# A change to a kernel

A Trainium2 kernel in raw Bass. Each change is traced through the code before it is run; then its result is given, and at the end why.

## The inputs

From the reference program:

~~~python
kernel_name = 'mk_seq_postln_d1_jaxref_r8_7c2ab9'
~~~

The reference program's inputs, by name, type and shape:

~~~text
L0_attn_x: float32 [8, 256, 256]
L0_attn_Wq: float32 [256, 256]
L0_attn_Wk: float32 [64, 256]
L0_attn_Wv: float32 [64, 256]
L0_attn_Wo: float32 [256, 256]
L0_ffn_gate_w: float32 [32, 256]
L0_ffn_w11: float32 [32, 128, 256]
L0_ffn_w33: float32 [32, 128, 256]
L0_ffn_w22: float32 [32, 256, 128]
L0_ffn_sw1: float32 [256, 256]
L0_ffn_sw2: float32 [256, 256]
L0_ffn_sw3: float32 [256, 256]
~~~

## The kernel

This version passes the check below. Parts that the changes do not touch are left out, as marked.

~~~python
from contextlib import ExitStack
import concourse.bass as bass
from concourse import mybir
F32 = mybir.dt.float32
F32R = mybir.dt.float32r
BF16 = mybir.dt.bfloat16
I32 = mybir.dt.int32
U32 = mybir.dt.uint32
ALU = mybir.AluOpType
ACT = mybir.ActivationFunctionType
AX = mybir.AxisListType
P = 128
BATCH, SEQ, DIM = 8, 256, 256
TOKENS = BATCH * SEQ
TILES = TOKENS // P
KC = DIM // P
HEADS, GROUPS, HD = 16, 4, 16
REP = HEADS // GROUPS
PAIRS = HEADS // 2
QSCALE = 0.25
EXPERTS, INTER = 32, 128
RGROUPS, TOPG, TOPK = 8, 4, 6
ROUTE_SCALE = 2.5
EPS = 1e-5
ROW = DIM + 2
REGION = P + TOKENS
SLOTS = TOKENS * TOPK // P + EXPERTS
W_CHUNKS = 24
W_CHUNK = EXPERTS * 3 * INTER * KC // W_CHUNKS
FIN_STEPS = 17
NO_ROW = 1 << 20
LN_STEPS = 10
GATE_STEPS = 24
F_STATS = 7
V_BLANK = 2
PACKS_BLANK = V_BLANK + 4
BIG = 3.0e38
VECTOR_COPIES = (0, 2, 3)
UNROLL = 8
PACKED = 4
C_ID, C_TRI, C_IOTA, C_SLOT, C_PACK, C_END = 0, 128, 256, 288, 289, 321
def need(eng, semaphore, value):
    if not isinstance(value, int) or value > 0:
        eng.wait_ge(semaphore, value)
def need_apart(eng, semaphore, value, passed):
    need(eng, semaphore, value)
    if not isinstance(value, int):
        eng.sem_inc(passed, 1)
class Turn:
    def __init__(self, eng, turn, slot=None):
        self.eng, self.turn, self.slot = eng, turn, slot
        self.first = isinstance(turn, int) and turn == 0
        self.counts = {}
    def count(self, ahead, by):
        if (ahead, by) not in self.counts:
            value = by * (self.turn + 1 + ahead)
            self.counts[ahead, by] = value if isinstance(value, int) else self.eng.snap(value)
        return self.counts[ahead, by]
    def exists(self, k, ahead):
        at = self.slot if self.slot is not None else (k if self.first else UNROLL + k)
        return 0 <= at + ahead < SLOTS
    def wait(self, eng, semaphores, k, ahead, by=1, again=0):
        at = k + ahead
        d = at // UNROLL + again
        if d < -1:
            raise ValueError("not held in a register")
        need(eng, semaphores[at % UNROLL], self.count(d, by))
def build(nc, xT, x, wq, wk, wv, wo, bias, consts, gate_w, expert_weights, sw1, sw3, sw2, out):
    ctx, early = ExitStack(), ExitStack()
    with ctx:
        def sb(name, shape, dt=F32, where=ctx):
            return where.enter_context(nc.sbuf_tensor(name, shape, dt))
        def sem(name):
            return ctx.enter_context(nc.semaphore(name))
        def sems(name):
            return [sem(f"{name}{k}") for k in range(UNROLL)]
        def dram(name, shape, dt=F32):
            return nc.dram_tensor(name, shape, dt, kind="Internal").ap()
# ... lines 79 to 133 left out
        before = sb("before", [P, EXPERTS])
# ... lines 135 to 145 left out
        wk_sb = sb("wk_sb", [P, KC, P], F32, early)
        wv_sb = sb("wv_sb", [P, KC, GROUPS * HD], F32, early)
        xt = [sb(f"xt{i}", [P, KC, SEQ], F32, early) for i in range(2)]
# ... lines 149 to 184 left out
        bank = [ctx.enter_context(nc.psum_tensor(f"bank{i}", [P, 512], F32)) for i in range(8)]
        S_BANK, T_BANK, O_BANK, KV_BANK, Q_BANK = bank[0:3], bank[3:5], bank[5], bank[6], bank[7]
# ... lines 187 to 193 left out
        q_projected, q_hi_ready, q_lo_ready = sem("q_projected"), sem("q_hi_ready"), sem("q_lo_ready")
        kv_projected, k_hi_ready, k_lo_ready = sem("kv_projected"), sem("k_hi_ready"), sem("k_lo_ready")
        v_copied = sem("v_copied")
        qk_stored = sem("qk_stored")
# ... lines 198 to 203 left out
        x1t_ready, x1t_copied = sem("x1t_ready"), sem("x1t_copied")
# ... lines 205 to 221 left out
        block = ctx.enter_context(nc.Block())
        LOGITS = KV_BANK[:, SEQ + P:SEQ + P + 2 * EXPERTS]
        RANKS = [KV_BANK[:, SEQ + P + EXPERTS * (2 + t):SEQ + P + EXPERTS * (3 + t)] for t in range(2)]
        SCORES = [S_BANK[0], S_BANK[1], S_BANK[2], S_BANK[1]]
        DOWN = [O_BANK, S_BANK[2]]
        def attention_loop(eng, body):
            body(0, 0, 0, False, False, True)
            body(1, 1, 0, True, False, True)
            with eng.Fori(1, BATCH // 2 - 1) as h:
                body(2 * h, 0, h, True, True, True)
                body(2 * h + 1, 1, h, True, True, True)
            body(BATCH - 2, 0, BATCH // 2 - 1, True, True, True)
            body(BATCH - 1, 1, BATCH // 2 - 1, True, True, False)
        def slot_loop(eng, step):
            for k in range(UNROLL):
                step(k, Turn(eng, 0))
            with eng.Fori(0, (SLOTS // UNROLL - 2) // 2) as i:
                for j in (1, 2):
                    turn = Turn(eng, 2 * i + j)
                    for k in range(UNROLL):
                        step(k, turn)
            for s in range(SLOTS - UNROLL, SLOTS + 2):
                step(s % UNROLL, Turn(eng, s // UNROLL, s))
        def pair_loop(eng, body):
            body(0, 0, 0)
            with eng.Fori(0, (TILES // 2 - 2) // 2) as i:
                body(2 * i + 1, 1, i)
                body(2 * i + 2, 0, i + 1)
            body(TILES // 2 - 1, 1, TILES // 4 - 1)
        @block.sync
        def _(sp):
            def load_xt(b, par):
                need(sp, kv_projected, b - 1)
                sp.dma_start(xt[par][:], xT[:, bass.ds(b * SEQ, SEQ)].rearrange("(c p) t -> p c t", p=P)
                             ).then_inc(xt_loaded[par], 16)
            def load_xn(b, par):
                need(sp, ln_step, LN_STEPS * (b - 2) + 1)
                sp.dma_start(xn[par][:], x[bass.ds(b * SEQ, SEQ), :].rearrange("(t p) d -> p t d", p=P)
                             ).then_inc(xn_loaded[par], 16)
            def pack(b, par, h):
                need_apart(sp, qk_packed[1 - par], 96 * (h + par), passed)
                for c, (q_part, q_ready, k_part, k_ready) in enumerate((
                        (q_hi, q_hi_ready, k_hi, k_hi_ready), (q_lo, q_lo_ready, k_lo, k_lo_ready))):
                    sp.wait_ge(q_ready, b + 1)
                    sp.dma_start(q_scratch[:, c],
                                 q_part[:].rearrange("p m t -> p (m t)").bitcast(F32)).then_inc(qk_stored, 16)
                    sp.wait_ge(k_ready, b + 1)
                    sp.dma_start(k_scratch[:, c], k_part[:].bitcast(F32)).then_inc(qk_stored, 16)
                need_apart(sp, qk_stored, 64 * (b + 1), passed)
                need(sp, scores_ready, 16 * (b - 1))
                for a in range(2):
                    src = q_scratch[:, :, :, SEQ * a:SEQ * a + SEQ].rearrange("i c d t -> (c d) i t")
                    for c1 in range(2):
                        r = 64 * a + 32 * c1
                        sp.dma_start(q_pack[par][r:r + 32].bitcast(F32), src).then_inc(qk_packed[par], 16)
                ksrc = k_scratch.rearrange("g c n t -> (c n) g t")
                if isinstance(b, int) and b < 2:
                    sp.wait_ge(set_up, PACKS_BLANK)
                for a in range(2):
                    sp.dma_start(k_pack[par][64 * a:64 * a + 64, :, a, :].bitcast(F32), ksrc
                                 ).then_inc(qk_packed[par], 16)
            load_xt(0, 0)
            sp.dma_start(wq_sb[:], wq).then_inc(w_loaded, 16)
            pack(0, 0, 0)
            load_xt(1, 1)
            load_xn(0, 0)
            load_xn(1, 1)
            sp.dma_start(wo_sb[:], wo).then_inc(late_w_loaded, 16)
            sp.dma_start(gw_sb[:], gate_w).then_inc(late_w_loaded, 16)
            sp.dma_start(sw1_sb[:], sw1).then_inc(late_w_loaded, 16)
            sp.dma_start(sw3_sb[:], sw3).then_inc(late_w_loaded, 16)
            sp.dma_start(sw2_sb[:], sw2).then_inc(late_w_loaded, 16)
            sp.wait_ge(pool_set_up, 4)
            sp.dma_start(routed[EXPERTS * REGION:EXPERTS * REGION + P, :], empty[:]).then_inc(pads_written, 16)
            def write_pads(b):
                n = EXPERTS // BATCH
                pads = routed[bass.ds(REGION * n * b, REGION * n), :].rearrange("(e r) n -> r e n", r=REGION)[0:P]
                sp.dma_start(pads, empty[:].unsqueeze(1).to_broadcast([P, n, ROW])).then_inc(pads_written, 16)
            def keep_x1(b, par):
                sp.wait_ge(x1t_copied, b + 1)
                sp.dma_start(x_sum[:, bass.ds(2 * b, 2), :], x1[par][:]).then_inc(x1_kept[par], 16)
                sp.dma_start(x1T_all[:, :, bass.ds(b * SEQ, SEQ)], x1T[par][:]).then_inc(x1_kept[par], 16)
            def body(b, par, h, one_behind, two_behind, ahead):
                if ahead:
                    pack(b + 1, 1 - par, h + par)
                if not isinstance(b, int) or b + 2 < BATCH:
                    load_xt(b + 2, par)
                if one_behind:
                    if ahead:
                        load_xn(b + 1, 1 - par)
                    keep_x1(b - 1, 1 - par)
                if isinstance(b, int) and b == 1:
                    for i in range(BATCH):
                        write_pads(i)
            attention_loop(sp, body)
            sp.wait_ge(normed, 2 * BATCH)
            def load_weights(i, k):
                need(sp, late_loaded[k], 16 * i)
                at = bass.ds(W_CHUNK * (2 * i + k), W_CHUNK)
                sp.dma_start(expert_w[:, at], expert_weights[:, at]).then_inc(late_loaded[k], 16)
# ... lines 322 to 327 left out
            with sp.Fori(W_CHUNKS // 4, W_CHUNKS // 2) as i:
                for k in range(2):
                    load_weights(i, k)
            sp.wait_ge(pads_written, 16 * (BATCH + 1))
            sp.wait_ge(scattered, 16 * 2 * TOPK * BATCH)
            sp.wait_ge(fin_step, FIN_STEPS + 3)
            def load_slot(s, k, turn):
                at = sp.value_load(slot_tab[0:1, bass.ds(s, 1)], min_val=0, max_val=EXPERTS * REGION)
                if turn is not None:
                    sp.wait_ge(ey_ready[k], turn)
                sp.dma_start(xg[k][:], routed[bass.ds(at, P), :]).then_inc(xg_loaded[k], 16)
# ... lines 339 to 346 left out
            def load_y(p, par, h):
                for t in range(2):
                    need(sp, y_loaded[2 * par + t], 16 * h)
                    sp.dma_start(rows_y[:, bass.ds(2 * p + t, 1), :].rearrange("p a n -> p (a n)"),
                                 y_view[bass.ds(2 * p + t, 1)].rearrange("a p n -> (a p) n")
                                 ).then_inc(y_loaded[2 * par + t], 16)
# ... lines 353 to 358 left out
                sp.wait_ge(out_stored[k], 16 * TILES // 4)
        @block.tensor
        def _(pe):
            def project_q(b, par, h):
                pe.wait_ge(xt_loaded[par], 16 * (h + 1))
                need(pe, q_lo_ready, b)
                need(pe, x1t_copied, b - 2)
                for m in range(2):
                    for c in range(KC):
                        last = pe.matmul(Q_BANK[:, SEQ * m:SEQ * m + SEQ], wq_sb[:, c, P * m:P * m + P],
                                         xt[par][:, c, :], start=(c == 0), stop=(c == KC - 1))
                last.then_inc(q_projected, 1)
            def project_kv(b, par):
                need(pe, k_lo_ready, b)
                need(pe, gate_exp, b - 2)
                for c in range(KC):
                    pe.matmul(KV_BANK[:, 0:SEQ], wk_sb[:, c, :], xt[par][:, c, :],
                              start=(c == 0), stop=(c == KC - 1))
                for t in range(2):
                    at = SEQ + GROUPS * HD * t
                    for c in range(KC):
                        last = pe.matmul(KV_BANK[:, at:at + GROUPS * HD], xt[par][:, c, P * t:P * t + P],
                                         wv_sb[:, c, :], start=(c == 0), stop=(c == KC - 1))
                last.then_inc(kv_projected, 1)
            def scores(b, par, h, g, u):
                pair, qb = u // 2, u % 2
                unit = 16 * b + 4 * g + u
                if g == 0 and u == 0:
                    pe.wait_ge(qk_packed[par], 96 * (h + 1))
                need(pe, biased, 2 * (unit - (4 if u % 2 == 0 else 2)) + 2)
                n = (qb + 1) * P
                pe.matmul(SCORES[u][:, 0:2 * n], q_pack[par][:, 2 * g + pair, P * qb:P * qb + P],
                          k_pack[par][:, g, :, 0:n], start=True, stop=True).then_inc(scores_ready, 1)
            def turn_probs(b, g, j):
                n = 12 * b + 3 * g + j
                pb = T_BANK[(3 * g + j) % 2]
                if j < 2:
                    pe.wait_ge(probs_ready, 32 * b + 8 * g + 4 * j + 4)
                need(pe, pt_copied, n - 1)
                if j < 2:
                    for r in (2 * j, 2 * j + 1):
                        for qb in range(2):
                            at = SEQ * (r % 2) + P * qb
                            last = pe.transpose(pb[:, at:at + P], probs[g % 2][qb][:, r, 0:P], ident)
                else:
                    for r in range(REP):
                        last = pe.transpose(pb[:, P * r:P * r + P], probs[g % 2][1][:, r, P:2 * P], ident)
                last.then_inc(pt_ready, 1)
            def values(b, par, g):
                pe.wait_ge(pt_copied, 12 * b + 3 * g + 3)
                if g == 0:
                    pe.wait_ge(v_copied, b + 1)
                need(pe, normed, 2 * b + g // 2)
                for kb, pT in ((0, pT0[g % 2]), (1, pT1[g % 2])):
# ... lines 413 to 423 left out
                    last = pe.transpose(O_BANK[:, SEQ + P * qb:SEQ + P * qb + P], l_wide[:, qb, :], ident)
                last.then_inc(l_turned, 1)
            def project_out(b, par):
                pe.wait_ge(normed, 2 * b + 2)
                if isinstance(b, int) and b == 0:
                    pe.wait_ge(late_w_loaded, 16 * 5)
                pe.wait_ge(q_lo_ready, min(b + 3, BATCH) if isinstance(b, int) else b + 3)
                need(pe, x1t_copied, b)
                for t in range(2):
                    for c in range(KC):
                        last = pe.matmul(Q_BANK[:, DIM * t:DIM * t + DIM], attn_T[par][:, c, P * t:P * t + P],
                                         wo_sb[:, c, :], start=(c == 0), stop=(c == KC - 1))
                last.then_inc(wo_done, 1)
            def turn_x1(b, par):
                pe.wait_ge(x1_ready, 2 * b + 2)
                for c in range(KC):
                    for t in range(2):
                        last = pe.transpose(Q_BANK[:, SEQ * c + P * t:SEQ * c + P * t + P],
                                            x1[par][:, t, P * c:P * c + P], ident)
                last.then_inc(x1t_ready, 1)
            def gate(b, par):
                pe.wait_ge(x1t_copied, b + 1)
                need(pe, picks, 2 * b)
                for t in range(2):
                    for c in range(KC):
                        last = pe.matmul(LOGITS[:, EXPERTS * t:EXPERTS * t + EXPERTS], x1T[par][:, c, P * t:P * t + P],
                                         gw_sb[:, c, :], start=(c == 0), stop=(c == KC - 1))
                last.then_inc(logits_ready, 1)
            def ranks(b, par):
                pe.wait_ge(gate_step, GATE_STEPS * b + 22)
                for t in range(2):
                    at = RANKS[t]
                    pe.matmul(at, tri[:], chosen[:, t, :], start=True, stop=False)
                    last = pe.matmul(at, ones_b[:], seen[par][t][:], start=False, stop=True)
                last.then_inc(ranks_ready, 1)
            def body(b, par, h, one_behind, two_behind, ahead):
                o = 1 - par
                for g in range(GROUPS):
                    for u in range(4):
                        if g < GROUPS - 1:
                            scores(b, par, h, g + 1, u)
                        elif ahead:
                            scores(b + 1, o, h + par, 0, u)
                        if u < 3:
                            turn_probs(b, g, u)
                        if (g, u) == (0, 1) and ahead:
                            project_q(b + 1, o, h + par)
                            project_kv(b + 1, o)
                        if g == 3 and u == 1 and one_behind:
                            turn_x1(b - 1, o)
                    if g > 0:
                        values(b, par, g - 1)
                    if g == 0:
                        if one_behind:
                            values(b - 1, o, GROUPS - 1)
                    if g == 1 and one_behind:
                        project_out(b - 1, o)
                    if g == 2 and two_behind:
                        ranks(b - 2, par)
                    if g == 3 and one_behind:
                        gate(b - 1, o)
            pe.wait_ge(w_loaded, 16 * 3)
            project_q(0, 0, 0)
            project_kv(0, 0)
            for u in range(4):
                scores(0, 0, 0, 0, u)
            pe.wait_ge(tables_loaded, 16 * (GROUPS + 1))
            attention_loop(pe, body)
            def shared_up(tb, m):
                n = 512
# ... lines 494 to 502 left out
            def shared_down(tb):
                pe.wait_ge(sh_act, 2 * tb + 2)
                for t in range(4):
                    need(pe, sh_added, 4 * tb + t - 1)
                    for m in range(2):
                        last = pe.matmul(DOWN[t % 2][:, 0:DIM], sh_a[m][:, P * t:P * t + P],
                                         sw2_sb[:, m, :], start=(m == 0), stop=(m == 1))
                    last.then_inc(sh_down, 1)
# ... lines 511 to 524 left out
            shared_up(2, 1)
            pe.wait_ge(picks, 2 * BATCH)
            pe.matmul(LOGITS[:, 0:EXPERTS], ones_b[:], seen[0][0][:], start=True, stop=True).then_inc(counts_ready, 1)
            shared_up(3, 0)
            shared_down(2)
# ... lines 530 to 539 left out
            pe.wait_ge(sh_added, TILES)
            def turn_rows(k, turn, ahead):
                at = (k + ahead) % UNROLL
                turn.wait(pe, xg_loaded, k, ahead, 16)
                for c in range(KC):
                    last = pe.transpose((KV_BANK, Q_BANK)[at % 2][:, P * c:P * c + P],
                                        xg[at][:, P * c:P * c + P], ident)
                last.then_inc(xg_turned[at], 1)
            def gate_up(k, turn, e):
                turn.wait(pe, xg_copied, k, 0)
                for c in range(KC):
                    last = pe.matmul(S_BANK[k % 2][:, 0:2 * INTER], xgT[k % 4][:, c, :],
                                     w13_sb[:, bass.ds(e, 1), c, :].rearrange("p a n -> p (a n)"),
                                     start=(c == 0), stop=(c == KC - 1))
                last.then_inc(gu_ready[k], 1)
            def turn_act(k, turn):
                at = (k - 1) % UNROLL
                turn.wait(pe, e_act, k, -1)
                pe.transpose(T_BANK[at % 2][:, 0:P], ea[at % 2][:], ident).then_inc(ea_turned[at], 1)
            def down(k, turn, e):
                at = (k - 2) % UNROLL
                turn.wait(pe, ea_copied, k, -2)
                if not turn.exists(k, 0):
                    turn.wait(pe, ey_ready, k, -4)
                pe.matmul(DOWN[at % 2][:, 0:DIM], eaT[at % 2][:],
                          w2_sb[:, bass.ds(e, 1), :].rearrange("p a n -> p (a n)"),
                          start=True, stop=True).then_inc(e_down[at], 1)
            def experts_of(word):
                return pe.value_load(packed_tab[0:1, bass.ds(word, 1)], min_val=0, max_val=EXPERTS ** PACKED - 1)
            def expert_in(word, k):
                return pe.snap((word >> (5 * (k % PACKED))) & (EXPERTS - 1), min_val=0, max_val=EXPERTS - 1)
            words = {}
            def step(k, turn):
                first_word = turn.turn * (UNROLL // PACKED)
                if k % PACKED == 0 and turn.exists(k, 0):
                    words[k // PACKED] = experts_of(first_word + k // PACKED)
                if turn.exists(k, 0):
                    gate_up(k, turn, expert_in(words[k // PACKED], k))
                if turn.exists(k, 2):
                    turn_rows(k, turn, 2)
                if turn.exists(k, -2):
                    if k == 0:
                        words[-1] = experts_of(first_word - 1)
                    down(k, turn, expert_in(words[(k - 2) // PACKED], k - 2))
                if turn.exists(k, -1):
                    turn_act(k, turn)
# ... lines 586 to 602 left out
        def _(act):
            act.dma_start(wk_sb[:], wk).then_inc(w_loaded, 16)
            act.dma_start(wv_sb[:], wv).then_inc(w_loaded, 16)
            act.dma_start(cst[:], consts).then_inc(tables_loaded, 16)
            for g in range(GROUPS):
                heads = slice(REP * g, REP * g + REP)
                act.dma_start(bias_sb[:, heads], bias[:, heads]).then_inc(tables_loaded, 16)
            act.preload_act_table_set("natural_log_exp_and_others")
            def split_q(b):
                act.wait_ge(q_projected, b + 1)
                need(act, qk_stored, 64 * b)
                act.activation(q_hi[:].rearrange("p m t -> p (m t)"), Q_BANK[:], ACT.Copy, scale=QSCALE
                               ).then_inc(q_hi_ready, 1)
            def split_kv(b, par):
                act.wait_ge(kv_projected, b + 1)
                act.activation(k_hi[:], KV_BANK[:, 0:SEQ], ACT.Copy).then_inc(k_hi_ready, 1)
                need(act, pv_done, 4 * (b - 1))
                if isinstance(b, int) and b < 2:
                    act.wait_ge(set_up, V_BLANK)
                act.activation(v_sb[par][:, :, :, HD:2 * HD],
                               KV_BANK[:, SEQ:SEQ + P].rearrange("p (t g d) -> p t g d", t=2, g=GROUPS), ACT.Copy
                               ).then_inc(v_copied, 1)
            def exps(b, b_par, g, u):
                pair, qb = u // 2, u % 2
                unit = 16 * b + 4 * g + u
                n = (qb + 1) * P
                if u == 0:
                    need(act, pt_ready, 3 * (4 * b + g - 1))
                for r in range(2):
                    head = REP * (g % 2) + 2 * pair + r
                    act.wait_ge(biased, 2 * unit + r + 1)
                    act.activation(probs[g % 2][qb][:, 2 * pair + r, :], s_neg[u][:, r, 0:n], ACT.Exp,
                                   bias=m_neg[:, u, r:r + 1], scale=-1.0,
                                   accum_out=row_sum[b_par][:, g // 2, qb, head:head + 1]).then_inc(probs_ready, 1)
# ... lines 637 to 645 left out
            def ln_first_root(b):
                act.wait_ge(ln_step, LN_STEPS * b + 6)
                act.activation(small[:, 1, :], small[:, 0, :], ACT.Ln).then_inc(ln_root, 1)
                act.wait_ge(ln_root, 2 * b + 1)
                act.activation(small[:, 2, :], small[:, 1, :], ACT.Exp, scale=-0.5).then_inc(ln_root, 1)
            def copy_x1t(b, par, h):
                act.wait_ge(x1t_ready, b + 1)
                need(act, x1_kept[par], 32 * h)
                act.activation(x1T[par][:].rearrange("p c t -> p (c t)"), Q_BANK[:], ACT.Copy
                               ).then_inc(x1t_copied, 1)
            def gate_exps(b):
                act.wait_ge(logits_ready, b + 1)
                act.activation(e_neg[:].rearrange("p t e -> p (t e)"), LOGITS,
                               ACT.Exp, scale=-1.0).then_inc(gate_exp, 1)
            def copy_x1_rows(b, par, t):
                act.wait_ge(x1_ready, 2 * b + 2)
                need(act, scattered, 16 * 2 * TOPK * b)
                act.activation(rows[:, t, :, 0:DIM], x1[par][:, t, :].unsqueeze(1).to_broadcast([P, TOPK, DIM]),
                               ACT.Copy).then_inc(rows_copied, 1)
            def body(b, par, h, one_behind, two_behind, ahead):
                o = 1 - par
                for g in range(GROUPS):
                    if g == 0 and two_behind:
                        gate_exps(b - 2)
                    for u in range(4):
                        if 0 < u < 3 or (u == 3 and g not in VECTOR_COPIES):
                            copy_pt(b, g, u - 1)
                        if g < GROUPS - 1:
                            exps(b, par, g + 1, u)
                        elif ahead:
                            exps(b + 1, o, 0, u)
                        if (g, u) == (0, 2) and ahead:
                            split_q(b + 1)
                            split_kv(b + 1, o)
                        if g == 2 and u == 2 and one_behind:
                            ln_first_root(b - 1)
                        if g == 3 and u == 1 and one_behind:
                            copy_x1t(b - 1, o, h - 1 + par)
                        if two_behind and (g, u) in ((2, 3), (3, 3)):
                            copy_x1_rows(b - 2, par, g - 2)
            split_q(0)
            split_kv(0, 0)
            for u in range(4):
                exps(0, 0, 0, u)
            attention_loop(act, body)
            def shared_silu(tb, m):
                act.wait_ge(sh_up, 2 * tb + m + 1)
                need(act, sh_act, 2 * tb + m - 1)
                act.activation(sh_g[m][:], S_BANK[m][:], ACT.Silu).then_inc(sh_silu, 1)
# ... lines 695 to 710 left out
            shared_silu(3, 1)
            def copy_rows(k, turn, ahead):
                at = (k + ahead) % UNROLL
                turn.wait(act, xg_turned, k, ahead)
                act.activation(xgT[at % 4][:].rearrange("p c t -> p (c t)"),
                               (KV_BANK, Q_BANK)[at % 2][:, 0:DIM], ACT.Copy).then_inc(xg_copied[at], 1)
            def step(k, turn):
                if k >= UNROLL - 2 and turn.exists(k, 0):
                    turn.wait(act, ey_sent, k, 0, 16, again=-1)
                if turn.exists(k, 0):
                    turn.wait(act, gu_ready, k, 0)
                    act.activation(eg[k % 4][:], S_BANK[k % 2][:, 0:INTER], ACT.Silu).then_inc(e_silu[k], 1)
                if turn.exists(k, -2):
                    at = (k - 2) % UNROLL
                    turn.wait(act, e_down, k, -2)
                    if k >= 2:
                        turn.wait(act, ey_sent, k, -2, 16, again=-1)
                    act.activation(ey[at], DOWN[at % 2][:, 0:DIM], ACT.Copy,
                                   scale=xg[at][:, DIM + 1:DIM + 2]).then_inc(ey_ready[at], 1)
                if turn.exists(k, 2):
                    copy_rows(k, turn, 2)
# ... lines 732 to 744 left out
            def final(p, par, h):
                if not isinstance(p, int) or p > 0:
                    final_apply(p - 1, 1 - par, h - 1 + par)
                act.wait_ge(f_stat, F_STATS * p + F_STATS)
                act.activation(f_small[:, par, 1, :], f_small[:, par, 0, :], ACT.Ln).then_inc(f_root, 1)
                act.wait_ge(f_root, 2 * p + 1)
                act.activation(f_small[:, par, 2, :], f_small[:, par, 1, :], ACT.Exp, scale=-0.5).then_inc(f_root, 1)
# ... lines 752 to 755 left out
        def _(dve):
# ... lines 757 to 763 left out
            dve.memset(one_row[:], 1.0).then_inc(set_up, 1)
            dve.wait_ge(tables_loaded, 16 * (GROUPS + 1))
            dve.tensor_copy(tri[:], cst[:, C_TRI:C_TRI + P]).then_inc(set_up, 1)
            def split_q(b):
                dve.wait_ge(q_hi_ready, b + 1)
                need(dve, qk_stored, 64 * b)
                dve.scalar_tensor_tensor(q_lo[:].rearrange("p m t -> p (m t)"), Q_BANK[:], QSCALE,
                                         q_hi[:].rearrange("p m t -> p (m t)").bitcast(F32),
                                         ALU.mult, ALU.subtract).then_inc(q_lo_ready, 1)
            def split_k(b):
                dve.wait_ge(v_copied, b + 1)
                need(dve, qk_stored, 64 * b)
                dve.tensor_tensor(k_lo[:], KV_BANK[:, 0:SEQ], k_hi[:].bitcast(F32), ALU.subtract
                                  ).then_inc(k_lo_ready, 1)
            def bias_max(b, g, u):
                pair, qb = u // 2, u % 2
                unit = 16 * b + 4 * g + u
                n = (qb + 1) * P
                if u == 0:
                    need(dve, probs_ready, 2 * (unit - 4) + 2)
                need_apart(dve, scores_ready, unit + 1, passed)
                for r in range(2):
                    dve.tensor_tensor_reduce(
                        out=s_neg[u][:, r, 0:n], in0=SCORES[u][:, n * r:n * r + n],
                        in1=bias_sb[:, REP * g + 2 * pair + r, SEQ - n:SEQ], scale=-1.0, scalar=BIG,
                        op0=ALU.add, op1=ALU.min, accum_out=m_neg[:, u, r:r + 1]).then_inc(biased, 1)
            def copy_pt1(b, g):
                dve.wait_ge(pt_ready, 12 * b + 3 * g + 3)
                dve.wait_ge(pt_copied, 12 * b + 3 * g + 2)
                dve.tensor_copy(pT1[g % 2][:].rearrange("p r t -> p (r t)"), T_BANK[3 * g % 2][:]).then_inc(pt_copied, 1)
            def invert(b, par, pp):
                n = 2 * b + pp
                dve.wait_ge(probs_ready, 32 * b + 16 * pp + 16)
                need(dve, l_wide_ready, n)
                dve.reciprocal(l_inv[:], row_sum[par][:, pp].rearrange("p q h -> p (q h)")).then_inc(l_step, 1)
                dve.wait_ge(l_step, 2 * n + 1)
                need(dve, l_turned, n)
                dve.tensor_copy(l_wide[:].rearrange("p q (h d) -> p (q h) d", d=HD),
                                l_inv[:].unsqueeze(2).to_broadcast([P, 4 * REP, HD])).then_inc(l_wide_ready, 1)
            def norm(b, par, pp):
                n = 2 * b + pp
                dve.wait_ge(l_turned, n + 1)
                if pp == 0:
                    need(dve, wo_done, b - 1)
                need(dve, normed, n)
                dve.tensor_copy(l_rows[:], O_BANK[:, SEQ:2 * SEQ]).then_inc(l_step, 1)
                dve.wait_ge(l_step, 2 * n + 2)
                dve.tensor_tensor(attn_T[par][:, pp, :], O_BANK[:, 0:SEQ], l_rows[:], ALU.mult).then_inc(normed, 1)
# ... lines 812 to 847 left out
                def op(k, ins):
                    ins.then_inc(gate_step, 1)
                def after(k):
                    need_apart(dve, gate_step, n + k, passed)
# ... lines 852 to 915 left out
                    dve.wait_ge(picks, 2 * b + 2)
                    op(23, dve.tensor_reduce(rank[:], picked[:], AX.X, ALU.add))
                    after(23)
                    need(dve, scattered, 16 * 2 * TOPK * b)
                    op(24, dve.scalar_tensor_tensor(position[:], top_idx[:, :, 0:TOPK], float(REGION), rank[:],
                                                    ALU.mult, ALU.add))
            def body(b, par, h, one_behind, two_behind, ahead):
                o = 1 - par
                for g in range(GROUPS):
                    for u in range(4):
                        if g < GROUPS - 1:
                            bias_max(b, g + 1, u)
                        elif ahead:
                            bias_max(b + 1, 0, u)
                        if u == 3 and g in VECTOR_COPIES:
                            copy_pt1(b, g)
                        if two_behind:
                            part = {(0, 1): 0, (1, 1): 1, (1, 3): 2, (3, 1): 3}.get((g, u))
                            if part is not None:
                                router(b - 2, par, part)
                        if (g, u) == (1, 0) and one_behind:
                            norm(b - 1, o, 1)
                        if (g, u) == (0, 3) and ahead:
                            split_q(b + 1)
                            split_k(b + 1)
                        if (g, u) == (1, 3):
                            invert(b, par, 0)
                        if one_behind:
                            if (g, u) == (2, 2):
                                ln_stats(b - 1, o, h - 1 + par)
                            if (g, u) == (2, 3):
                                ln_apply(b - 1, o, h - 1 + par)
                        if (g, u) == (3, 0):
                            norm(b, par, 0)
                        if (g, u) == (3, 3):
                            invert(b, par, 1)
            split_q(0)
            split_k(0)
            for u in range(4):
                bias_max(0, 0, u)
            attention_loop(dve, body)
            def shared_act(tb, m):
                dve.wait_ge(sh_silu, 2 * tb + m + 1)
                need(dve, sh_down, 4 * tb)
                dve.tensor_tensor(sh_a[m][:], T_BANK[m][:], sh_g[m][:], ALU.mult).then_inc(sh_act, 1)
            def shared_add(tb):
                for i in range(2):
                    dve.wait_ge(x1_kept[i], 32 * (tb + 1))
                for t in range(4):
                    tile = x_sum[:, 4 * tb + t, :]
                    dve.wait_ge(sh_down, 4 * tb + t + 1)
                    dve.tensor_tensor(tile, DOWN[t % 2][:, 0:DIM], tile, ALU.add).then_inc(sh_added, 1)
# ... lines 968 to 1021 left out
            def step(k, turn):
                if turn.exists(k, 0):
                    turn.wait(dve, e_silu, k, 0)
                    turn.wait(dve, ey_sent, k, 0, 16, again=-1)
                    dve.tensor_tensor(out_row[:, k:k + 1], xg[k][:, DIM:DIM + 1],
                                      again[:, bass.ds(UNROLL * turn.turn + k, 1)], ALU.add)
                    dve.tensor_tensor(ea[k % 2][:], S_BANK[k % 2][:, INTER:2 * INTER], eg[k % 4][:], ALU.mult
                                      ).then_inc(e_act[k], 1)
                if turn.exists(k, -1):
                    at = (k - 1) % UNROLL
                    turn.wait(dve, ea_turned, k, -1)
                    dve.tensor_copy(eaT[at % 2][:], T_BANK[at % 2][:, 0:P]).then_inc(ea_copied[at], 1)
            dve.wait_ge(fin_step, FIN_STEPS + 3)
            slot_loop(dve, step)
            def final_stage2(p, par):
                dve.wait_ge(f_root, 2 * p + 2)
                polish(f_fin, 5 * p, f_small[:, par], 2)
                dve.scalar_tensor_tensor(f_small[:, par, 7, :], f_mv[:, par, :, 0], -1.0, f_small[:, par, 6, :],
                                         ALU.mult, ALU.mult).then_inc(f_fin, 1)
# ... lines 1041 to 1065 left out
        def _(pool):
            pool.memset(empty[:, 0:DIM], 0.0).then_inc(pool_set_up, 1)
            pool.memset(empty[:, DIM:DIM + 1], float(NO_ROW)).then_inc(pool_set_up, 1)
            pool.memset(empty[:, DIM + 1:ROW], 0.0).then_inc(pool_set_up, 1)
            pool.iota(codes[:], [[P * TOPK, TILES], [1, TOPK]], base=0, channel_multiplier=TOPK
                      ).then_inc(pool_set_up, 1)
            def dispatch(b, par):
                need_apart(pool, scattered, 16 * 2 * TOPK * b, passed)
                pool.tensor_copy(rows[:, :, :, DIM:DIM + 1],
                                 codes[:, bass.ds(2 * b, 2), :].unsqueeze(3)).then_inc(codes_copied, 1)
                need_apart(pool, gate_step, GATE_STEPS * b + 18, passed)
                pool.tensor_copy(rows[:, :, :, DIM + 1:ROW], weight[:].unsqueeze(3)).then_inc(codes_copied, 1)
                need_apart(pool, gate_step, GATE_STEPS * b + GATE_STEPS, passed)
                need_apart(pool, codes_copied, 2 * b + 2, passed)
                need_apart(pool, rows_copied, 2 * b + 2, passed)
                for t in range(2):
                    for j in range(TOPK):
                        pool.indirect_dma_start(
                            routed, bass.IndirectOffsetOnAxis(ap=position[:, t, j:j + 1], axis=0),
                            rows[:, t, j, :], None).then_inc(scattered, 16)
            pool.wait_ge(pool_set_up, 4)
            dispatch(0, 0)
            with pool.Fori(0, (BATCH - 2) // 2) as i:
                dispatch(2 * i + 1, 1)
                dispatch(2 * i + 2, 0)
            dispatch(BATCH - 1, 1)
            def send(k, count):
                need_apart(pool, ey_ready[k], count, passed)
                pool.indirect_dma_start(
                    expert_out, bass.IndirectOffsetOnAxis(ap=out_row[:, k:k + 1], axis=0),
                    ey[k], None, bounds_check=TOKENS * TOPK - 1, oob_is_err=False
                ).then_inc(ey_sent[k], 16)
            with pool.Fori(0, SLOTS // UNROLL) as i:
                count = pool.snap(i + 1)
                for k in range(UNROLL):
                    send(k, count)
            def final(p, par, h):
                pool.wait_ge(y_loaded[2 * par + 1], 16 * (h + 1))
                need(pool, f_summed, p - 1)
                row = rows_y[:, bass.ds(2 * p + 1, 1), :].rearrange("p a n -> p (a n)")
                pool.tensor_tensor(y_half[par][:].rearrange("p c d -> p (c d)"), row[:, 0:2 * DIM],
                                   row[:, 2 * DIM:4 * DIM], ALU.add).then_inc(f_paired, 1)
            pair_loop(pool, final)
_OUT = (BATCH, SEQ, DIM)
def _constants():
    import numpy as np
    c = np.zeros((P, C_END), np.float32)
    c[:, C_ID:C_ID + P] = np.eye(P)
    c[:, C_TRI:C_TRI + P] = np.triu(np.ones((P, P)), 1)
    c[:, C_IOTA:C_IOTA + EXPERTS] = np.arange(EXPERTS)
    c[:, C_SLOT] = np.arange(P)
    slots = np.arange(SLOTS)
    c[slots, C_PACK + slots // PACKED] = EXPERTS ** (slots % PACKED)
    slopes = ((2.0 ** (-8.0 / HEADS)) ** np.arange(1, HEADS + 1)).astype(np.float32)
    dist = (P + np.arange(P))[:, None] - np.arange(SEQ)[None, :]
    root = np.sqrt(np.maximum(dist, 0).astype(np.float32))
    bias = -slopes[None, :, None] * root[:, None, :]
    return c, np.where(dist[:, None, :] >= 0, bias, np.float32(-1e30)).astype(np.float32)
def kernel(L0_attn_x, L0_attn_Wq, L0_attn_Wk, L0_attn_Wv, L0_attn_Wo, L0_ffn_gate_w,
# ... lines 1125 to 1128 left out
    def chunks(w):
        t = np.asarray(w).T
        return np.ascontiguousarray(t.reshape(-1, P, t.shape[1]).transpose(1, 0, 2))
    x = np.asarray(L0_attn_x).reshape(TOKENS, DIM)
    wq = np.asarray(L0_attn_Wq).reshape(PAIRS, 2, HD, DIM).transpose(1, 0, 2, 3).reshape(DIM, DIM)
    wk = np.asarray(L0_attn_Wk).reshape(GROUPS, 1, HD, DIM).repeat(2, 1).reshape(P, DIM)
    w13 = np.stack([np.asarray(L0_ffn_w11), np.asarray(L0_ffn_w33)], 1).reshape(EXPERTS, 2 * INTER, KC, P)
    w2 = np.asarray(L0_ffn_w22).transpose(2, 0, 1).reshape(P, -1)
    consts, bias = _constants()
    arrays = {
        "xT": np.ascontiguousarray(x.T), "x": x,
        "wq": chunks(wq), "wk": chunks(wk), "wv": chunks(L0_attn_Wv),
        "wo": chunks(L0_attn_Wo),
        "bias": bias, "consts": consts, "gate_w": chunks(L0_ffn_gate_w),
        "expert_weights": np.concatenate([w13.transpose(3, 0, 2, 1).reshape(P, -1), w2], 1),
        "sw1": chunks(L0_ffn_sw1), "sw3": chunks(L0_ffn_sw3), "sw2": chunks(L0_ffn_sw2),
    }
    nc = bacc.Bacc("TRN2", target_bir_lowering=False, num_devices=1)
    args = {n: nc.dram_tensor(n, a.shape, mybir.dt.from_np(a.dtype), kind="ExternalInput").ap()
            for n, a in arrays.items()}
    out = nc.dram_tensor("out", _OUT, F32, kind="ExternalOutput").ap()
# ... lines 1150 to 1153 left out
~~~

## The check

Each version is built for the chip and then run in the instruction-level simulator with its race detector on. The run must end, and the outputs must be finite and agree with the reference within bounds. A version can fail by a data race, a semaphore race, a deadlock, NaN or inf, wrong values, a read of memory that it has not written, or a refusal by the build. The simulator fills memory that was never written with NaN and refuses most reads of bytes that still belong to an earlier tile.

## Change 1, to the kernel above

~~~diff
--- before.py
+++ after.py
@@ -225,13 +225,13 @@
         SCORES = [S_BANK[0], S_BANK[1], S_BANK[2], S_BANK[1]]
         DOWN = [O_BANK, S_BANK[2]]
         def attention_loop(eng, body):
-            body(0, 0, 0, False, False, True)
-            body(1, 1, 0, True, False, True)
+            body(0, 0, 0, False, False, True, True)
+            body(1, 1, 0, True, False, True, True)
             with eng.Fori(1, BATCH // 2 - 1) as h:
-                body(2 * h, 0, h, True, True, True)
-                body(2 * h + 1, 1, h, True, True, True)
-            body(BATCH - 2, 0, BATCH // 2 - 1, True, True, True)
-            body(BATCH - 1, 1, BATCH // 2 - 1, True, True, False)
+                body(2 * h, 0, h, True, True, True, True)
+                body(2 * h + 1, 1, h, True, True, True, True)
+            body(BATCH - 2, 0, BATCH // 2 - 1, True, True, True, False)
+            body(BATCH - 1, 1, BATCH // 2 - 1, True, True, False, False)
         def slot_loop(eng, step):
             for k in range(UNROLL):
                 step(k, Turn(eng, 0))
@@ -251,14 +251,14 @@
         @block.sync
         def _(sp):
             def load_xt(b, par):
-                need(sp, kv_projected, b - 1)
+                need(sp, kv_projected, b)
                 sp.dma_start(xt[par][:], xT[:, bass.ds(b * SEQ, SEQ)].rearrange("(c p) t -> p c t", p=P)
                              ).then_inc(xt_loaded[par], 16)
             def load_xn(b, par):
                 need(sp, ln_step, LN_STEPS * (b - 2) + 1)
                 sp.dma_start(xn[par][:], x[bass.ds(b * SEQ, SEQ), :].rearrange("(t p) d -> p t d", p=P)
                              ).then_inc(xn_loaded[par], 16)
-            def pack(b, par, h):
+            def store_qk(b, par, h):
                 need_apart(sp, qk_packed[1 - par], 96 * (h + par), passed)
                 for c, (q_part, q_ready, k_part, k_ready) in enumerate((
                         (q_hi, q_hi_ready, k_hi, k_hi_ready), (q_lo, q_lo_ready, k_lo, k_lo_ready))):
@@ -267,6 +267,7 @@
                                  q_part[:].rearrange("p m t -> p (m t)").bitcast(F32)).then_inc(qk_stored, 16)
                     sp.wait_ge(k_ready, b + 1)
                     sp.dma_start(k_scratch[:, c], k_part[:].bitcast(F32)).then_inc(qk_stored, 16)
+            def pack(b, par):
                 need_apart(sp, qk_stored, 64 * (b + 1), passed)
                 need(sp, scores_ready, 16 * (b - 1))
                 for a in range(2):
@@ -282,8 +283,12 @@
                                  ).then_inc(qk_packed[par], 16)
             load_xt(0, 0)
             sp.dma_start(wq_sb[:], wq).then_inc(w_loaded, 16)
-            pack(0, 0, 0)
             load_xt(1, 1)
+            store_qk(0, 0, 0)
+            pack(0, 0)
+            store_qk(1, 1, 0)
+            pack(1, 1)
+            load_xt(2, 0)
             load_xn(0, 0)
             load_xn(1, 1)
             sp.dma_start(wo_sb[:], wo).then_inc(late_w_loaded, 16)
@@ -301,11 +306,13 @@
                 sp.wait_ge(x1t_copied, b + 1)
                 sp.dma_start(x_sum[:, bass.ds(2 * b, 2), :], x1[par][:]).then_inc(x1_kept[par], 16)
                 sp.dma_start(x1T_all[:, :, bass.ds(b * SEQ, SEQ)], x1T[par][:]).then_inc(x1_kept[par], 16)
-            def body(b, par, h, one_behind, two_behind, ahead):
-                if ahead:
-                    pack(b + 1, 1 - par, h + par)
-                if not isinstance(b, int) or b + 2 < BATCH:
-                    load_xt(b + 2, par)
+            def body(b, par, h, one_behind, two_behind, ahead, two_ahead):
+                if two_ahead:
+                    store_qk(b + 2, par, h + 1)
+                if not isinstance(b, int) or b + 3 < BATCH + 1:
+                    load_xt(b + 3, 1 - par)
+                if two_ahead:
+                    pack(b + 2, par)
                 if one_behind:
                     if ahead:
                         load_xn(b + 1, 1 - par)
@@ -362,24 +369,29 @@
             def project_q(b, par, h):
                 pe.wait_ge(xt_loaded[par], 16 * (h + 1))
                 need(pe, q_lo_ready, b)
-                need(pe, x1t_copied, b - 2)
+                need(pe, x1t_copied, b - 3)
                 for m in range(2):
                     for c in range(KC):
                         last = pe.matmul(Q_BANK[:, SEQ * m:SEQ * m + SEQ], wq_sb[:, c, P * m:P * m + P],
                                          xt[par][:, c, :], start=(c == 0), stop=(c == KC - 1))
                 last.then_inc(q_projected, 1)
-            def project_kv(b, par):
-                need(pe, k_lo_ready, b)
+            def project_kv(b, par, of_v, of_k):
+                need(pe, k_lo_ready, b + 1)
+                need(pe, v_copied, b)
                 need(pe, gate_exp, b - 2)
-                for c in range(KC):
-                    pe.matmul(KV_BANK[:, 0:SEQ], wk_sb[:, c, :], xt[par][:, c, :],
-                              start=(c == 0), stop=(c == KC - 1))
-                for t in range(2):
-                    at = SEQ + GROUPS * HD * t
+                if of_v:
+                    for t in range(2):
+                        at = SEQ + GROUPS * HD * t
+                        for c in range(KC):
+                            last = pe.matmul(KV_BANK[:, at:at + GROUPS * HD], xt[par][:, c, P * t:P * t + P],
+                                             wv_sb[:, c, :], start=(c == 0), stop=(c == KC - 1))
+                    if not of_k:
+                        last.then_inc(kv_projected, 1)
+                if of_k:
                     for c in range(KC):
-                        last = pe.matmul(KV_BANK[:, at:at + GROUPS * HD], xt[par][:, c, P * t:P * t + P],
-                                         wv_sb[:, c, :], start=(c == 0), stop=(c == KC - 1))
-                last.then_inc(kv_projected, 1)
+                        last = pe.matmul(KV_BANK[:, 0:SEQ], wk_sb[:, c, :], xt[1 - par][:, c, :],
+                                         start=(c == 0), stop=(c == KC - 1))
+                    last.then_inc(kv_projected, 1)
             def scores(b, par, h, g, u):
                 pair, qb = u // 2, u % 2
                 unit = 16 * b + 4 * g + u
@@ -427,7 +439,7 @@
                 pe.wait_ge(normed, 2 * b + 2)
                 if isinstance(b, int) and b == 0:
                     pe.wait_ge(late_w_loaded, 16 * 5)
-                pe.wait_ge(q_lo_ready, min(b + 3, BATCH) if isinstance(b, int) else b + 3)
+                pe.wait_ge(q_lo_ready, min(b + 4, BATCH) if isinstance(b, int) else b + 4)
                 need(pe, x1t_copied, b)
                 for t in range(2):
                     for c in range(KC):
@@ -456,7 +468,7 @@
                     pe.matmul(at, tri[:], chosen[:, t, :], start=True, stop=False)
                     last = pe.matmul(at, ones_b[:], seen[par][t][:], start=False, stop=True)
                 last.then_inc(ranks_ready, 1)
-            def body(b, par, h, one_behind, two_behind, ahead):
+            def body(b, par, h, one_behind, two_behind, ahead, two_ahead):
                 o = 1 - par
                 for g in range(GROUPS):
                     for u in range(4):
@@ -466,9 +478,11 @@
                             scores(b + 1, o, h + par, 0, u)
                         if u < 3:
                             turn_probs(b, g, u)
-                        if (g, u) == (0, 1) and ahead:
-                            project_q(b + 1, o, h + par)
-                            project_kv(b + 1, o)
+                        if (g, u) == (0, 1):
+                            if two_ahead:
+                                project_q(b + 2, par, h + 1)
+                            if ahead:
+                                project_kv(b + 1, o, True, two_ahead)
                         if g == 3 and u == 1 and one_behind:
                             turn_x1(b - 1, o)
                     if g > 0:
@@ -484,7 +498,9 @@
                         gate(b - 1, o)
             pe.wait_ge(w_loaded, 16 * 3)
             project_q(0, 0, 0)
-            project_kv(0, 0)
+            project_kv(-1, 1, False, True)
+            project_q(1, 1, 0)
+            project_kv(0, 0, True, True)
             for u in range(4):
                 scores(0, 0, 0, 0, u)
             pe.wait_ge(tables_loaded, 16 * (GROUPS + 1))
@@ -613,9 +629,12 @@
                 need(act, qk_stored, 64 * b)
                 act.activation(q_hi[:].rearrange("p m t -> p (m t)"), Q_BANK[:], ACT.Copy, scale=QSCALE
                                ).then_inc(q_hi_ready, 1)
-            def split_kv(b, par):
+            def split_k(b):
                 act.wait_ge(kv_projected, b + 1)
+                need(act, qk_stored, 64 * b)
                 act.activation(k_hi[:], KV_BANK[:, 0:SEQ], ACT.Copy).then_inc(k_hi_ready, 1)
+            def copy_v(b, par):
+                act.wait_ge(kv_projected, b + 2)
                 need(act, pv_done, 4 * (b - 1))
                 if isinstance(b, int) and b < 2:
                     act.wait_ge(set_up, V_BLANK)
@@ -662,7 +681,7 @@
                 need(act, scattered, 16 * 2 * TOPK * b)
                 act.activation(rows[:, t, :, 0:DIM], x1[par][:, t, :].unsqueeze(1).to_broadcast([P, TOPK, DIM]),
                                ACT.Copy).then_inc(rows_copied, 1)
-            def body(b, par, h, one_behind, two_behind, ahead):
+            def body(b, par, h, one_behind, two_behind, ahead, two_ahead):
                 o = 1 - par
                 for g in range(GROUPS):
                     if g == 0 and two_behind:
@@ -674,9 +693,12 @@
                             exps(b, par, g + 1, u)
                         elif ahead:
                             exps(b + 1, o, 0, u)
-                        if (g, u) == (0, 2) and ahead:
-                            split_q(b + 1)
-                            split_kv(b + 1, o)
+                        if (g, u) == (0, 2):
+                            if ahead:
+                                copy_v(b + 1, o)
+                            if two_ahead:
+                                split_q(b + 2)
+                                split_k(b + 2)
                         if g == 2 and u == 2 and one_behind:
                             ln_first_root(b - 1)
                         if g == 3 and u == 1 and one_behind:
@@ -684,7 +706,10 @@
                         if two_behind and (g, u) in ((2, 3), (3, 3)):
                             copy_x1_rows(b - 2, par, g - 2)
             split_q(0)
-            split_kv(0, 0)
+            split_k(0)
+            split_q(1)
+            copy_v(0, 0)
+            split_k(1)
             for u in range(4):
                 exps(0, 0, 0, u)
             attention_loop(act, body)
@@ -771,7 +796,7 @@
                                          q_hi[:].rearrange("p m t -> p (m t)").bitcast(F32),
                                          ALU.mult, ALU.subtract).then_inc(q_lo_ready, 1)
             def split_k(b):
-                dve.wait_ge(v_copied, b + 1)
+                dve.wait_ge(k_hi_ready, b + 1)
                 need(dve, qk_stored, 64 * b)
                 dve.tensor_tensor(k_lo[:], KV_BANK[:, 0:SEQ], k_hi[:].bitcast(F32), ALU.subtract
                                   ).then_inc(k_lo_ready, 1)
@@ -919,7 +944,7 @@
                     need(dve, scattered, 16 * 2 * TOPK * b)
                     op(24, dve.scalar_tensor_tensor(position[:], top_idx[:, :, 0:TOPK], float(REGION), rank[:],
                                                     ALU.mult, ALU.add))
-            def body(b, par, h, one_behind, two_behind, ahead):
+            def body(b, par, h, one_behind, two_behind, ahead, two_ahead):
                 o = 1 - par
                 for g in range(GROUPS):
                     for u in range(4):
@@ -935,9 +960,9 @@
                                 router(b - 2, par, part)
                         if (g, u) == (1, 0) and one_behind:
                             norm(b - 1, o, 1)
-                        if (g, u) == (0, 3) and ahead:
-                            split_q(b + 1)
-                            split_k(b + 1)
+                        if (g, u) == (0, 3) and two_ahead:
+                            split_q(b + 2)
+                            split_k(b + 2)
                         if (g, u) == (1, 3):
                             invert(b, par, 0)
                         if one_behind:
@@ -951,6 +976,8 @@
                             invert(b, par, 1)
             split_q(0)
             split_k(0)
+            split_q(1)
+            split_k(1)
             for u in range(4):
                 bias_max(0, 0, u)
             attention_loop(dve, body)
@@ -1136,7 +1163,7 @@
     w2 = np.asarray(L0_ffn_w22).transpose(2, 0, 1).reshape(P, -1)
     consts, bias = _constants()
     arrays = {
-        "xT": np.ascontiguousarray(x.T), "x": x,
+        "xT": np.pad(x.T, ((0, 0), (0, SEQ))), "x": x,
         "wq": chunks(wq), "wk": chunks(wk), "wv": chunks(L0_attn_Wv),
         "wo": chunks(L0_attn_Wo),
         "bias": bias, "consts": consts, "gate_w": chunks(L0_ffn_gate_w),
~~~

### Trace

1. Diff, in order.
- attention_loop: bodies take `two_ahead`, False for b=6 and b=7.
- load_xt: the wait becomes kv_projected >= b. It touches xt.
- pack is split into store_qk (q/k scratch, qk_stored) and pack (q_pack, k_pack, qk_packed). The prologue now covers batches 0 and 1 and adds load_xt(2, 0).
- SP body: store_qk(b+2), load_xt(b+3, 1-par), pack(b+2).
- project_q: x1t_copied wait is b-3. project_kv: V of b and K of b+1, in KV_BANK.
- project_out: q_lo_ready wait is b+4. The PE body and prologue shift.
- ACT: split_k and copy_v are separated, in a new order.
- DVE: split_k waits for k_hi_ready, and both splits run two ahead.
- xT gets 256 padding columns.

2. Prologue: can it deadlock? SP issues load_xt(0) and wq; load_xt(1) then waits for kv_projected >= 1. PE runs project_q(0), then `project_kv(-1, 1, False, True)`, whose waits are 0, -1 and -3, all skipped. It reads xt[0] and raises kv_projected to 1. project_q(1) needs xt_loaded[1] >= 16 and q_lo_ready >= 1. project_kv(0) needs k_lo_ready >= 1 and brings kv_projected to 2. ACT runs split_q(0), split_k(0) at count 1, split_q(1) with qk_stored >= 64, copy_v(0) at 2, split_k(1) at 2. SP's last store of batch 0 comes after both DVE splits. Nothing waits on a later item of its own chain.

3. xt reuse. load_xt(b) overwrites batch b-2. Its last reader is V in project_kv(b-2), which brings kv_projected to b. `need(sp, kv_projected, b)` is exact: load 2 waits for 2, load 5 for 5, load 8 for 8.
Parity: b+3 goes to 1-par, as it should. project_q(b+2, par, h+1) waits for 16(h+2). At b=0 that is 32 (loads 0, 2); at b=3 (h=1) 48 (loads 1, 3, 5); at b=5 (h=2) 64. K of b+2 follows project_q(b+2) on PE, so its input has landed.

4. Scratch and pack buffers. store_qk(b+2) waits for qk_packed[1-par] >= 96(h+1+par). At b=0 this is 96 for batch 1; at b=1 it is 192 on qk_packed[0], batch 2 (packs 0, 2); each pack adds six times 16. pack(b+2) waits for scores_ready >= 16(b+1), so all scores of batch b have finished with that parity. PE's wait for 96(h+1) passed before those scores, so increments of the next pack cannot meet it. qk_stored is waited on in full before the next store batch. q_hi and k_hi are rewritten only after 64 per earlier batch. These close.

5. Q_BANK. project_q(b+2) in body b waits for q_lo_ready b+2 and x1t_copied b-1. The latter is copy_x1t(b-2) from body b-1. project_out(b-1) waits for b+3, meaning Q(b+2) has been split: 4 in body 1, 8 in body 5, min(9, 8)=8 in body 6, 8 in body 7. All are reachable counts.

6. KV_BANK. Does DVE split_k, now on k_hi_ready, meet ACT's V read? ACT issues copy_v(b+1), split_q(b+2), split_k(b+2). The PSUM page of the Trainium skill gives ScalarE a strict FIFO, so k_hi_ready b+3 follows the V read. PE overwrites V and K only after `need(pe, v_copied, b)` and `need(pe, k_lo_ready, b + 1)`. The logits were read by gate_exps, covered by gate_exp.
Body 6 has no DVE split_k, but ACT's copy_v(7) still reads the bank. ranks(4) at g=2 writes it. Before that, turn_probs(6, 1, 0) waits for probs_ready 204, which includes exps issued after copy_v(7). The order holds. gate(b-1) follows x1t_copied b, which needs DVE's ln_apply after its split.
K and V groups each finish before another start, so the cleared bits harm nothing.

7. Last counts. Body 5 runs project_kv(6), kv_projected 8. Body 6 runs project_kv(7, V only), 9, with last.then_inc under `if not of_k`. copy_v(7) waits for 9. pv_done for copy_v(b+1) is 4b. values(b-1, 3) at the end of g=0 needs nothing that ACT issues after its (0, 2) position, since both pt copies precede it. No cycle.

8. SP progress. In body b pack(b+2) stalls until scores of b end in g=2. load_xt(b+3) precedes it, and keep_x1(b-1) waits for g=3 events. PE in body b does not need pack(b+2); scores(b+1) use the pack issued in the previous body. Closed.

9. Which loads exist? `if not isinstance(b, int) or b + 3 < BATCH + 1` issues 3 and 4 in bodies 0 and 1, then unconditionally 5, 6, 7, 8 in the Fori. Load 8 reads columns 2048 to 2303, which the padding to 2304 makes legal. It writes xt[0]. Who waits for its completion? xt_loaded[0] reaches 80, but the largest wait is project_q(6, 0, 3), at 64. The diff adds no wait for 80, and the former program only reached 64, so no unchanged wait on `xt_loaded[0]` asks for it.

10. Does anything touch that memory later? xt is allocated with `early`, a second ExitStack apart from ctx, with wk_sb and wv_sb. After attention_loop, SP waits for `normed >= 2 * BATCH` before writing expert_w, 98304 bytes per partition, by DMA. That wait fits space taken over from the attention phase. The allocations that fix the overlap lie in a left-out part, so the exact alias is inferred. The normed wait covers compute readers of xt; load 8 is consumed by no matmul. The Trainium skill's DMA page says two DMAs are not ordered even on one queue, and only the full semaphore shows landing. No wait on `xt_loaded[0]` then orders the xt[0] write before a later write or read of the reused bytes. In time the load probably lands long before, so values would not suffer; a race detector judging order may report it.

11. Operands and names: k_lo, q_lo and the copies keep their engines and memories; the four bodies of the attention loop all accept the seventh argument. Nothing grows in SBUF.

12. Weighing: every other counter closes. The single likely fault is the unused eighth-batch load into xt[0], never awaited on its own semaphore before the early region is reused. It exists on every schedule, subject to the unseen overlap. The forecast is a data race.

Verdict before the run: it fails with a data race (chance of passing: 39 in 100).

### Result

The version passed the check. It also gave the right result on a Trainium2 chip.

## Why change 1 passed

A near version deadlocked:

~~~text
DeadlockException: Deadlock detected!
simulate(): machine quiescent with 34 timeline(s) still parked — deadlock:
  core 0 I-121: parked on SemWait { wait: SyncWait { sync_type: semaphore, id: 113, ant_name: Some("q_hi_ready"), wait_mode: sem_ge_imm, wait_value: Some(4), wait_reg: None }, receive_overhead_ns: 0 }
  core 0 I-3824: parked on SemWait { wait: SyncWait { sync_type: semaphore, id: 125, ant_name: Some("biased"), wait_mode: sem_ge_imm, wait_value: Some(45), wait_reg: None }, receive_overhead_ns: 8 }
[cut]
~~~

From that version to this one:

~~~diff
--- before.py
+++ after.py
@@ -370,5 +370,5 @@
                 pe.wait_ge(xt_loaded[par], 16 * (h + 1))
                 need(pe, q_lo_ready, b)
-                need(pe, x1t_copied, b - 2)
+                need(pe, x1t_copied, b - 3)
                 for m in range(2):
                     for c in range(KC):
~~~

The place where this could most easily have broken is the last wait of project_q. Body b now projects batch b+2 at (0, 1), so `need(pe, x1t_copied, b - 3)` asks for b-1 in body numbers. That count comes from `copy_x1t` of batch b-2, issued in body b-1. It covers the last reader of Q_BANK before project_q overwrites the bank, and is already reachable.

The near version had `b - 2`, which asks for b. In body 1, project_q(3) then needs x1t_copied 1. That comes from copy_x1t(0), which needs turn_x1(0), and PE issues turn_x1(0) only at (3, 1) of the same body. PE waits for its own later instruction.

The message fits. I-121 waits for q_hi_ready 4, likely SP in store_qk(3), since DVE's split_q(3) stands after bias_max work that is still blocked. I-3824 waits for biased 45 = 2·22 + 1, ACT's exps for unit 22 (batch 1, group 1, u 2). PE scores that unit at (0, 2), just behind the stuck project_q. PE's own line is not printed. The rule, that a queue cannot pass a wait met only by its own later work, follows from the code.

On the other side, project_out(b-1) waits for q_lo_ready b+3, so the projected Q is split before reuse.

The trace in hindsight. Step 10 went wrong. It turned load 8 into the forecast although it conceded that "the exact alias is inferred". Load 8 exists, and no printed wait asks for 80 on xt_loaded[0]. However, `early` shows only that xt has a separate lifetime, not which bytes later share it. What was printed supported a doubt at most: SP issues pack(7) behind load 8, and PE's wait for `qk_packed[1]` at 384 was not weighed. Step 12 said it "exists on every schedule, subject to the unseen overlap", and still made it the forecast. The passing version has this load. The run reported no race, which does not prove an order for it on the chip.

Step 5 had the right count for x1t_copied but spent one sentence on it and never asked what one more would do.

Step 6 has a false count. probs_ready 204 covers batch 6, group 1, u 0 and 1, which ACT issues before copy_v(7). The order comes from the next wait, turn_probs(6, 1, 1) at 208. That includes u 3, issued at (0, 3) after copy_v(7), and it still precedes ranks(4) at g = 2.

To carry over. When a stage is moved one batch earlier in a software pipeline, rewrite each of its waits in body numbers, and check that the count still covers the last reader and is not produced by a later instruction of the same queue. Do not rank a race as certain when the overlap of the two buffers is only inferred.
